# A change to a kernel

A Trainium2 kernel in raw Bass. Each change is traced through the code before it is run; then its result is given, and at the end why.

## The inputs

From the reference program:

~~~python
kernel_name = 'mk_adaln_ffn_d4_seqx_r8_61a915'
~~~

The reference program's inputs, by name, type and shape:

~~~text
x: float32 [64, 32, 128]
cond_1024: float32 [64, 128]
L0_cond_Wx: float32 [128, 128]
L0_cond_Wh: float32 [128, 128]
L0_cond_b: float32 [128]
L0_ffn_w_router: float32 [8, 128]
L0_ffn_W1: float32 [8, 512, 128]
L0_ffn_b1: float32 [8, 512]
L0_ffn_W2: float32 [8, 128, 512]
L0_ffn_b2: float32 [8, 128]
L0_ffn_Ws1: float32 [512, 128]
L0_ffn_bs1: float32 [512]
L0_ffn_Ws2: float32 [128, 512]
L0_ffn_bs2: float32 [128]
L1_cond_Wx: float32 [128, 512]
L1_cond_Wh: float32 [128, 512]
L1_cond_b: float32 [512]
L1_ffn_W_up: float32 [64, 1024]
L1_ffn_A_up: float32 [64, 64, 32]
L1_ffn_B_up: float32 [64, 64, 32]
L1_ffn_scale_up: float32 [1]
L1_ffn_bias_up: float32 [4096]
L1_ffn_W_down: float32 [64, 4096]
L1_ffn_A_down: float32 [64, 32, 64]
L1_ffn_B_down: float32 [64, 32, 64]
L1_ffn_scale_down: float32 [1]
L1_ffn_bias_down: float32 [1024]
L2_cond_W_f: float32 [128, 128]
L2_cond_b_f: float32 [128]
L2_cond_W_i: float32 [128, 128]
L2_cond_b_i: float32 [128]
L2_cond_W_h: float32 [128, 128]
L2_cond_b_h: float32 [128]
L2_ffn_router_w: float32 [8, 128]
L2_ffn_gate_w: float32 [8, 352, 128]
L2_ffn_up_w: float32 [8, 352, 128]
L2_ffn_down_w: float32 [8, 128, 352]
L3_cond_W_z: float32 [128, 128]
L3_cond_U_z: float32 [128, 128]
L3_cond_C_z: float32 [128, 128]
L3_cond_b_z: float32 [128]
L3_cond_W_r: float32 [128, 128]
L3_cond_U_r: float32 [128, 128]
L3_cond_C_r: float32 [128, 128]
L3_cond_b_r: float32 [128]
L3_cond_W: float32 [128, 128]
L3_cond_U: float32 [128, 128]
L3_cond_C: float32 [128, 128]
L3_cond_b: float32 [128]
L3_ffn_router_w: float32 [8, 128]
L3_ffn_router_bias: float32 [8]
L3_ffn_sw1: float32 [128, 256]
L3_ffn_sw3: float32 [128, 256]
L3_ffn_sw2: float32 [256, 128]
L3_ffn_ew1: float32 [8, 128, 128]
L3_ffn_ew2: float32 [8, 128, 128]
~~~

## The kernel

This version passes the check below. Parts that the changes do not touch are left out, as marked.

~~~python
from contextlib import ExitStack
import numpy as np
import concourse.bass as bass
from concourse import mybir
F32 = mybir.dt.float32
F32R = mybir.dt.float32r
BF16 = mybir.dt.bfloat16
U32 = mybir.dt.uint32
ACT = mybir.ActivationFunctionType
ALU = mybir.AluOpType
AX = mybir.AxisListType.X
P = 128
T = 32
N = 64
TOK = T * N
# ... lines 16 to 20 left out
def chain(eng, sem, start=0):
    count = [start]
    def link(ins):
        count[0] += 1
        ins.then_inc(sem, 1)
        eng.wait_ge(sem, count[0])
        return count[0]
    return link
class Memory:
    semaphores = None
    def __init__(self, nc, tag):
        self.nc, self.tag, self.ctx = nc, tag, ExitStack()
    def __enter__(self):
        self.ctx.__enter__()
        return self
    def __exit__(self, *a):
        return self.ctx.__exit__(*a)
    def sb(self, name, shape, dt=F32):
        return self.ctx.enter_context(self.nc.sbuf_tensor(f"{self.tag}_{name}", shape, dt))
    def ps(self, name, shape, dt=F32):
        return self.ctx.enter_context(self.nc.psum_tensor(f"{self.tag}_{name}", shape, dt))
    def sem(self, name):
        return Memory.semaphores.enter_context(self.nc.semaphore(f"{self.tag}_{name}"))
    def block(self):
        return self.ctx.enter_context(self.nc.Block())
def load_state(nc, x, d, S):
    with Memory(nc, "load") as m:
        s_in, s_zero, s_id = m.sem("in"), m.sem("zero"), m.sem("id")
        block = m.block()
        @block.sync
        def _(sp):
            sp.dma_start(x[:], d["xT"]).then_inc(s_in, 16)
            sp.dma_start(S["cond"][:], d["condT"]).then_inc(s_in, 16)
            sp.wait_ge(s_in, 32)
        @block.gpsimd
        def _(pool):
            pool.memset(S["ident"][:], 0.0).then_inc(s_zero, 1)
            pool.wait_ge(s_zero, 1)
            pool.affine_select(out=S["ident"][:], in_=S["ident"][:], compare_op=ALU.not_equal, fill=1.0,
                               base=0, pattern=[[-1, P]], channel_multiplier=1).then_inc(s_id, 1)
            pool.wait_ge(s_id, 1)
            pool.memset(S["zero"][:], 0.0).then_inc(s_zero, 1)
            for e in range(8):
                pool.memset(S["code"][:, e:e + 1], float(8 - e)).then_inc(s_zero, 1)
def store_state(nc, x, out):
    with Memory(nc, "store") as m:
        s_out = m.sem("out")
        block = m.block()
        @block.sync
        def _(sp):
            sp.dma_start(out, x[:]).then_inc(s_out, 16)
            sp.wait_ge(s_out, 16)
H2 = P // 2
def halves_product(nc, out, w, right, start, stop):
    for m in range(2):
        half = slice(m * H2, (m + 1) * H2)
        last = nc.tensor.matmul(out[half], w[:, half], right, start=start, stop=stop)
    return last
# ... lines 79 to 84 left out
def rnn(nc, x, h, d, S):
    with Memory(nc, "rnn") as m:
# ... lines 87 to 89 left out
        s_w, s_x, s_pre, s_h, s_copied = (m.sem(k) for k in ("w", "x", "pre", "h", "copied"))
        block = m.block()
        @block.sync
        def _(sp):
            sp.dma_start(wx[:], d["l0_wx"]).then_inc(s_w, 16)
            sp.dma_start(wh[:], d["l0_wh"]).then_inc(s_w, 16)
            sp.dma_start(b[:], d["l0_b"]).then_inc(s_w, 16)
        @block.vector
        def _(dve):
            for t in range(2):
                nc.vector.tensor_copy(xs[:, t, :], x[:, t, :]).then_inc(s_x, 1)
            nc.vector.tensor_copy(state[:, 0, :], S["cond"][:]).then_inc(s_copied, 1)
            def step(t, j, more):
                dve.wait_ge(s_h, t + 1)
                if more:
                    nc.vector.tensor_copy(xs[:, j, :], x[:, t + 2, :]).then_inc(s_x, 1)
                nc.vector.tensor_copy(h[:, t + 1, :], state[:, 1 - j, :]).then_inc(s_copied, 1)
            over_steps(dve, step)
        @block.tensor
        def _(pe):
            def input_part(t, j):
                pe.wait_ge(s_x, t + 1)
                halves_product(nc, pre[:, j, 0:N], wx, xs[:, j, :], True, False)
            pe.wait_ge(s_w, 48)
            input_part(0, 0)
            pe.wait_ge(s_copied, 1)
            halves_product(nc, pre[:, 0, 0:N], wh, state[:, 0, :], False, True).then_inc(s_pre, 1)
            def step(t, j, more):
                if more or j == 0:
                    input_part(t + 1, 1 - j)
                    pe.wait_ge(s_h, t + 1)
                    halves_product(nc, pre[:, 1 - j, 0:N], wh, state[:, 1 - j, :], False, True).then_inc(s_pre, 1)
            over_steps(pe, step)
        @block.scalar
        def _(act):
            act.wait_ge(s_w, 48)
            nc.scalar.activation(warm[:], b[:], ACT.Tanh)
            def step(t, j, more):
                act.wait_ge(s_pre, t + 1)
                act.wait_ge(s_copied, t + 1)
                nc.scalar.activation(state[:, 1 - j, :], pre[:, j, 0:N], ACT.Tanh, bias=b[:]).then_inc(s_h, 1)
            over_steps(act, step)
def lstm(nc, x, h, d, S, beside):
    I, FORGET, O, CAND = range(4)
    ORDER = (CAND, I, FORGET, O)
    with Memory(nc, "lstm") as m:
# ... lines 136 to 140 left out
        s_w, s_x, s_pre, s_gates, s_own, s_c, s_tc, s_h = (
            m.sem(k) for k in ("w", "x", "pre", "gates", "own", "c", "tc", "h"))
        sync_beside, gpsimd_beside = beside(m)
        block = m.block()
        @block.sync
        def _(sp):
            sp.dma_start(wx[:], d["l1_wx"]).then_inc(s_w, 16)
            sp.dma_start(wh[:], d["l1_wh"]).then_inc(s_w, 16)
            sp.dma_start(b[:], d["l1_b"]).then_inc(s_w, 16)
            sync_beside(sp)
        @block.gpsimd
        def _(pool):
            gpsimd_beside(pool)
# ... lines 154 to 173 left out
        def _(act):
            act.wait_ge(s_w, 48)
            nc.scalar.activation(warm[:], b[:], ACT.Sigmoid)
            def step(t, j, more):
                for n, k in enumerate(ORDER):
                    act.wait_ge(s_pre, t * 4 + n + 1)
                    nc.scalar.activation(gates[:, k, :], pre[:, j, k, 0:N], ACT.Tanh if k == CAND else ACT.Sigmoid,
                                         bias=b[:, k:k + 1]).then_inc(s_gates, 1)
                act.wait_ge(s_c, t + 2)
                nc.scalar.activation(tc[:], c[:], ACT.Tanh).then_inc(s_tc, 1)
            over_steps(act, step)
        @block.vector
        def _(dve):
            nc.vector.tensor_copy(state[:, 0, :], S["cond"][:]).then_inc(s_h, 1)
            for t in range(2):
                nc.vector.tensor_copy(xs[:, t, :], x[:, t, :]).then_inc(s_x, 1)
            nc.vector.memset(c[:], 0.0).then_inc(s_c, 1)
            dve.wait_ge(s_c, 1)
            def step(t, j, more):
                dve.wait_ge(s_gates, t * 4 + 2)
                nc.vector.tensor_tensor(ig[:], gates[:, I, :], gates[:, CAND, :], ALU.mult).then_inc(s_own, 1)
                dve.wait_ge(s_gates, t * 4 + 3)
                nc.vector.tensor_tensor(fc[:], gates[:, FORGET, :], c[:], ALU.mult).then_inc(s_own, 1)
                dve.wait_ge(s_own, t * 2 + 2)
                nc.vector.tensor_tensor(c[:], fc[:], ig[:], ALU.add).then_inc(s_c, 1)
                dve.wait_ge(s_gates, t * 4 + 4)
                if more:
                    nc.vector.tensor_copy(xs[:, j, :], x[:, t + 2, :]).then_inc(s_x, 1)
                dve.wait_ge(s_tc, t + 1)
                nc.vector.tensor_tensor(state[:, 1 - j, :], gates[:, O, :], tc[:], ALU.mult).then_inc(s_h, 1)
                dve.wait_ge(s_h, t + 2)
                nc.vector.tensor_copy(h[:, t + 1, :], state[:, 1 - j, :])
            over_steps(dve, step)
E64 = 64
TB = T // 8
BLK = TB * N // 4
BPT = 4
class Turns:
    COUNT = BLK // BPT
    def __init__(self, depth):
        self.depth = depth
    def run(self, eng, step):
        for s in range(4):
            step(s, s % 2)
        with eng.Fori(2, self.COUNT // 2) as i:
            for j in range(2):
                step(i * 2 + j, j)
        for s in range(self.COUNT, self.COUNT + self.depth):
            step(s, s % 2)
def live(v):
    return not isinstance(v, int) or 0 <= v < Turns.COUNT
# ... lines 225 to 251 stand in the diff
    for r in range(2):
        link(nc.vector.tensor_copy(halves[:, r, :], logits(r)))
        link(nc.vector.max(top[:, r, :], halves[:, r, :]))
        link(nc.vector.max_index(idx[:, r, :], top[:, r, :], halves[:, r, :]))
    link(nc.vector.tensor_copy(idxf[:], idx[:]))
# ... lines 257 to 263 stand in the diff
        halves = m.sb("halves", [P, 2, E64])
        pr = m.sb("pr", [P, 2, 2])
        diff = m.sb("diff", [P, 2, 2])
        NBK = 8 * BLK // cls
        pb = m.sb("pb", [P, NBK])
        top, idx, idxf = m.sb("top", [P, 2, 8]), m.sb("idx", [P, 2, 8], U32), m.sb("idxf", [P, 2, 8])
        hot = m.sb("hot", [P, 2, 2, P], BF16)
# ... lines 271 to 283 stand in the diff
                    dst = probs_dram.rearrange("c (b k) -> b c k", k=2)[r * BLK // 2:(r + 1) * BLK // 2, :, :]
                else:
                    dst = probs_dram.rearrange("c (b k) -> c b k", k=2)[r, :, :]
                sp.dma_start(dst, pr[:, r, :]).then_inc(s_dram, 16)
            sp.wait_ge(s_dram, 32)
            w = P // cls
            for c in range(cls):
# ... lines 291 to 298 stand in the diff
                        half = slice(E64 * n, E64 * (n + 1))
                        last = nc.tensor.matmul(bankL[half, r, 0:E64], left[:, half], right, **flags)
                    return last
                mats(pe, r, emit).then_inc(s_logits, 1)
            pe.wait_ge(s_hot, 1)
            for r in range(2):
                for k in range(2):
                    nc.tensor.transpose(psT[:, r, k, 0:P], hot[:, r, k, :], K["identb"][:]).then_inc(s_T, 1)
        @block.vector
        def _(dve):
            link = chain(dve, s_own)
            dve.wait_ge(s_logits, 2)
            pick_two(nc, (top, idx, idxf, hot), link, lambda r: bankL[:, r, 0:E64], K, halves)
            nc.vector.tensor_tensor(diff[:, :, 0:1], top[:, :, 0:1], top[:, :, 1:2], ALU.subtract).then_inc(s_hot, 1)
            nc.vector.tensor_tensor(diff[:, :, 1:2], top[:, :, 1:2], top[:, :, 0:1], ALU.subtract).then_inc(s_diff, 1)
            dve.wait_ge(s_T, 4)
            for r in range(2):
                for k in range(2):
                    src = psT[:, r, k, 0:P]
                    if cls == 4:
                        dst = hotT[:].rearrange("p c (b k) -> p k b c", k=2)[:, k, r * BLK // 2:(r + 1) * BLK // 2, :]
                        src = src.rearrange("p (b c) -> p b c", c=4)
                    else:
                        dst = hotT[:].rearrange("p c (b k) -> p c k b", k=2)[:, r, k, :]
                    nc.vector.tensor_copy(dst, src).then_inc(s_hotT, 1)
            dve.wait_ge(s_pb, 16 * cls)
            dve.wait_ge(s_sc, 16)
            link(nc.vector.tensor_scalar(pb[:] if cls == 4 else prob[:], pb[:], sc[:], None, ALU.mult))
            if cls == 4:
                for q in range(2):
                    link(nc.vector.tensor_scalar(prob[:, :, q], pb[:], K["half4"][:, q:q + 1], None, ALU.mult))
        @block.scalar
        def _(act):
            act.wait_ge(s_diff, 1)
            act.wait_ge(s_hot, 1)
            nc.scalar.activation(pr[:], diff[:], ACT.Sigmoid).then_inc(s_pr, 1)
def kron_gather(nc, tag, K, tabs, hotT, dst, cls):
    w = P // cls
    PER = P // w
    COLS = BANK // PER
    TURNS = 2048 // P
    with Memory(nc, tag) as m:
        hm = [m.sb(f"hm{j}", [P, 2, P], BF16) for j in range(2)]
        lo = [m.sb(f"lo{j}", [E64, 2, P], BF16) for j in range(2)]
        out = m.ps("out", [P, 2, 2, BANK])
        s_stage, s_pick, s_gotA, s_gotB = (m.sem(k) for k in ("stage", "pick", "gotA", "gotB"))
        block = m.block()
        def loop(eng, turn):
            for v in range(2):
# ... lines 348 to 352 left out
        def _(pool):
            def turn(v, j):
                freed(pool, s_pick, v)
                for t in range(2):
                    c = bass.ds(v * P, P)
                    nc.gpsimd.tensor_copy(hm[j][:, t, :], K["hm"][tabs[t]][:, c]).then_inc(s_stage, 1)
                    nc.gpsimd.tensor_copy(lo[j][:, t, :], K["lo"][tabs[t]][:, c]).then_inc(s_stage, 1)
            loop(pool, turn)
        @block.tensor
        def _(pe):
            def turn(v, j):
                pe.wait_ge(s_stage, v * 4 + 4)
                freed(pe, s_gotA, v)
                freed(pe, s_gotB, v)
                for t in range(2):
                    for o in range(PER):
                        for c in range(cls):
                            at = out[c * w:(c + 1) * w, j, t, o * COLS:(o + 1) * COLS]
                            nc.tensor.matmul(at, hm[j][:, t, o * w:(o + 1) * w], hotT[:, c, :], start=True, stop=False)
                            last = nc.tensor.matmul(at, lo[j][:, t, o * w:(o + 1) * w], hotT[0:E64, c, :], start=False, stop=True)
                last.then_inc(s_pick, 1)
            loop(pe, turn)
        def put(t, v):
            return dst[t][:].rearrange("p c o -> p o c")[:, bass.ds(v * PER, PER), :]
        @block.scalar
        def _(act):
            def turn(v, j):
                act.wait_ge(s_pick, v + 1)
                nc.scalar.copy(put(0, v), out[:, j, 0, :].rearrange("p (o c) -> p o c", o=PER)).then_inc(s_gotA, 1)
            loop(act, turn)
        @block.vector
        def _(dve):
            def turn(v, j):
                dve.wait_ge(s_pick, v + 1)
                nc.vector.tensor_copy(put(1, v), out[:, j, 1, :].rearrange("p (o c) -> p o c", o=PER)).then_inc(s_gotB, 1)
            loop(dve, turn)
def kron_up(nc, d, K, rows, GA, GB, prob, H):
    with Memory(nc, "up") as m:
# ... lines 391 to 399 left out
        s_b, s_xm, s_px, s_xd, s_pv, s_vd, s_ph, s_h, s_ga, s_gb = (
            m.sem(k) for k in ("b", "xm", "px", "xd", "pv", "vd", "ph", "h", "ga", "gb"))
        block = m.block()
# ... lines 403 to 405 left out
        def _(sp):
            sp.dma_start(bias[:], d["k_bias_up"]).then_inc(s_b, 16)
        @block.gpsimd
        def _(pool):
            def step(s, j):
                if live(s):
                    freed(pool, s_px, s)
                    nc.gpsimd.tensor_tensor(
                        xm[:, j, :, :].rearrange("p b (n q t) -> p (b n) q t", n=4, q=4),
                        rows[:, bass.ds(s * 32 * BPT, 32 * BPT)].rearrange("p (r o t) -> p r o t", o=1, t=8)
                        .to_broadcast([P, 4 * BPT, 4, 8]),
                        K["mq"][:, 0:32].rearrange("p (o q t) -> p o q t", o=1, q=4).to_broadcast([P, 4 * BPT, 4, 8]),
                        ALU.mult).then_inc(s_xm, 1)
            turns.run(pool, step)
        @block.tensor
        def _(pe):
            pe.wait_ge(s_b, 16)
            def step(s, j):
                if live(s):
                    pe.wait_ge(s_xm, s + 1)
                    freed(pe, s_xd, s)
                    for b in range(BPT):
                        for n in range(4):
                            row = slice(32 * n, 32 * (n + 1))
                            last = nc.tensor.matmul(px[row, j, b * 32:(b + 1) * 32], xm[:, j, b, row], K["fold"], start=True, stop=True)
                    last.then_inc(s_px, 1)
                v, i = s - 1, (j + 1) % 2
                if live(v):
# ... lines 434 to 436 left out
                    for b in range(BPT):
                        last = nc.tensor.matmul(pv[:, i, b * P:(b + 1) * P], xd[:, i, b, :], ga[:, i, b, :],
                                                start=True, stop=True)
                    last.then_inc(s_pv, 1)
                v = s - 2
                if live(v):
# ... lines 443 to 445 left out
                    nc.tensor.matmul(ph[:, j, :], K["ident"][:], bias[:], start=True, stop=False)
                    for b in range(BPT):
                        for q in range(2):
                            half = slice(E64 * q, E64 * (q + 1))
                            for k in range(2):
                                last = nc.tensor.matmul(ph[half, j, b * P:(b + 1) * P], gb[half, j, b, k * E64:(k + 1) * E64],
                                                        vd[half, j, b, k, :], start=False, stop=(b, k) == (BPT - 1, 1))
                    last.then_inc(s_ph, 1)
            turns.run(pe, step)
        @block.vector
        def _(dve):
            def step(s, j):
                if live(s):
                    dve.wait_ge(s_px, s + 1)
                    freed(dve, s_pv, s)
                    nc.vector.tensor_tensor(
                        xd[:, j, :, :].rearrange("p b (n j) -> p b n j", n=4),
                        px[:, j, 0:32 * BPT].rearrange("p (b o j) -> p b o j", b=BPT, o=1).to_broadcast([P, BPT, 4, 32]),
                        K["mn"].rearrange("p (o n j) -> p o n j", o=1, n=4).to_broadcast([P, BPT, 4, 32]),
                        ALU.mult).then_inc(s_xd, 1)
                v, i = s - 1, (j + 1) % 2
                if live(v):
                    dve.wait_ge(s_pv, v + 1)
                    freed(dve, s_ph, v)
                    nc.vector.tensor_tensor(
                        vd[:, i, :, :, :].rearrange("p b k (m o) -> p (b k) m o", m=2),
                        pv[:, i, :].rearrange("p (w m o) -> p w m o", w=W, m=1).to_broadcast([P, W, 2, E64]),
                        prob[:, bass.ds(v * W, W), :].rearrange("p k (m o) -> p k m o", o=1).to_broadcast([P, W, 2, E64]),
# ... lines 474 to 476 left out
        def _(act):
            nc.scalar.activation(warm[:], K["ident"][:, 0:1], ACT.Gelu)
            def step(s, j):
# ... lines 480 to 489 left out
                if live(v):
                    act.wait_ge(s_ph, v + 1)
                    nc.scalar.activation(H[:, bass.ds(v * BPT, BPT), :, :].rearrange("p b n o -> p (b n o)"), ph[:, j, :],
                                         ACT.Gelu).then_inc(s_h, 1)
            turns.run(act, step)
def kron_down(nc, d, K, zero, x, GA, GB, prob, H, y):
    with Memory(nc, "down") as m:
        hs = m.sb("hs", [P, 2, 2 * BPT, E64])
        vs = m.sb("vs", [P, 2, 4 * BPT, 32])
        ym = m.sb("ym", [P, 2, BPT, 4, 32])
        ga = m.sb("ga", [P, 2, 2 * BPT, E64])
        gb = m.sb("gb", [P, 2, 4 * BPT, 32])
        bias = m.sb("bias", [P, 8])
        pv, py, pr = m.ps("pv", [P, 2, BANK]), m.ps("py", [P, 2, BANK]), m.ps("pr", [P, 2, BANK])
        s_b, s_hs, s_pv, s_vs, s_py, s_ym, s_pr, s_y, s_x, s_ga, s_gb = (
            m.sem(k) for k in ("b", "hs", "pv", "vs", "py", "ym", "pr", "y", "x", "ga", "gb"))
        block = m.block()
# ... lines 507 to 509 left out
        def _(sp):
            sp.dma_start(bias[:], d["k_bias_down"]).then_inc(s_b, 16)
        @block.gpsimd
        def _(pool):
            def step(s, j):
                if live(s):
                    freed(pool, s_pv, s)
                    nc.gpsimd.tensor_tensor(
                        hs[:, j, :, :].rearrange("p w o -> p (w o)"),
                        H[:, bass.ds(s * BPT, BPT), :, :].rearrange("p b n o -> p (b n o)"),
                        zero[:].to_broadcast([P, 2 * BPT * E64]), ALU.add).then_inc(s_hs, 1)
            turns.run(pool, step)
        @block.tensor
        def _(pe):
            def step(s, j):
# ... lines 525 to 534 left out
                if live(third):
                    freed(pe, s_y, third)
                    pe.wait_ge(s_ym, third + 1)
                    for c in range(4):
                        last = nc.tensor.matmul(pr[c * 32:(c + 1) * 32, i, 0:32 * BPT], K["fold"],
                                                ym[:, i, :, :, :].rearrange("p b n (t c) -> p (b n t) c", c=4)[:, :, c],
                                                start=True, stop=True)
                    last.then_inc(s_pr, 1)
                if live(first):
                    for w in range(2 * BPT):
                        for n in range(2):
                            half = slice(E64 * n, E64 * (n + 1))
                            last = nc.tensor.matmul(pv[half, j, w * E64:(w + 1) * E64], hs[half, j, w, :], ga[half, j, w, :],
                                                    start=True, stop=True)
                    last.then_inc(s_pv, 1)
                if live(second):
                    for b in range(BPT):
                        for n in range(2):
                            for q in range(2):
                                half = slice(E64 * q, E64 * (q + 1))
                                at = E64 * n + 32 * q
                                for k in range(2):
                                    w = 4 * b + 2 * n + k
                                    last = nc.tensor.matmul(py[at:at + 32, i, b * 32:(b + 1) * 32], vs[half, i, w, :],
                                                            gb[half, i, w, :], start=(k == 0), stop=(k == 1))
                    last.then_inc(s_py, 1)
            turns.run(pe, step)
        @block.vector
        def _(dve):
            def step(s, j):
                if live(s):
                    dve.wait_ge(s_pv, s + 1)
                    freed(dve, s_py, s)
                    nc.vector.tensor_tensor(
                        vs[:, j, :, :], pv[:, j, :].rearrange("p (w o) -> p w o", w=W),
                        prob[:, bass.ds(s * W, W)].rearrange("p (k o) -> p k o", o=1).to_broadcast([P, W, 32]),
                        ALU.mult).then_inc(s_vs, 1)
                v, i = s - 1, (j + 1) % 2
                if live(v):
                    dve.wait_ge(s_py, v + 1)
                    freed(dve, s_pr, v)
                    nc.vector.tensor_tensor(
                        ym[:, i, :, :, :],
                        py[:, i, 0:32 * BPT].rearrange("p (b o j) -> p b o j", b=BPT, o=1).to_broadcast([P, BPT, 4, 32]),
                        K["mns"].rearrange("p (o c j) -> p o c j", o=1, c=4).to_broadcast([P, BPT, 4, 32]),
                        ALU.mult).then_inc(s_ym, 1)
            turns.run(dve, step)
            dve.wait_ge(s_y, Turns.COUNT)
            dve.wait_ge(s_b, 16)
            for tb in range(TB):
                v = y[:, tb * BANK:(tb + 1) * BANK].rearrange("p (n t) -> p t n", t=8)
                xs = x[:, tb * 8:(tb + 1) * 8, :]
                nc.vector.tensor_tensor(xs, xs, v, ALU.add).then_inc(s_x, 1)
            dve.wait_ge(s_x, TB)
            for tb in range(TB):
                xs = x[:, tb * 8:(tb + 1) * 8, :]
                nc.vector.tensor_tensor(xs, xs, bias[:].rearrange("p (t o) -> p t o", o=1).to_broadcast([P, 8, N]), ALU.add).then_inc(s_x, 1)
        @block.scalar
        def _(act):
            def step(s, j):
                if live(s):
                    freed(act, s_pv, s)
                    nc.scalar.copy(ga[:, j, :, :].rearrange("p w o -> p (w o)"),
                                   GA[:, bass.ds(s * W, W), :].rearrange("p c o -> p (c o)")).then_inc(s_ga, 1)
                    freed(act, s_py, s)
                    nc.scalar.copy(gb[:, j, :, :].rearrange("p w o -> p (w o)"),
                                   GB[:, bass.ds(s * W, W), :].rearrange("p c o -> p (c o)")).then_inc(s_gb, 1)
                v, i = s - 3, (j + 1) % 2
                if live(v):
                    act.wait_ge(s_pr, v + 1)
                    nc.scalar.copy(y[:, bass.ds(v * 32 * BPT, 32 * BPT)], pr[:, i, 0:32 * BPT]).then_inc(s_y, 1)
            turns.run(act, step)
def kron_moe(nc, x, h, d, S, scratch):
    with Memory(nc, "kron") as m:
        cst = m.sb("cst", [P, 800])
        K = {"ident": S["ident"], "identb": m.sb("identb", [P, P], BF16)}
        at = 0
        for k, n in (("mq", P), ("mn", P), ("mns", P), ("iota", P), ("fold", 32),
                     ("half4", 2)):
            K[k] = cst[:, at:at + n]
            at += n
        rows = m.sb("rows", [P, TOK])
        H = m.sb("H", [P, BLK, 2, E64])
        GA, GB = m.sb("GA", [P, 2 * BLK, E64]), m.sb("GB", [P, 2 * BLK, E64])
        hotT = m.sb("hotT4", [P, 4, 2 * BLK], BF16)
# ... lines 620 to 632 stand in the diff
                                wup[:, t8, :], start=(t8 == 0), stop=(t8 == 7))
                return last
# ... lines 635 to 662 stand in the diff
            for tb in range(TB):
                nc.vector.tensor_copy(rows[:, tb * BANK:(tb + 1) * BANK].rearrange("p (n t) -> p t n", t=8),
                                      h[:, 1 + tb * 8:1 + (tb + 1) * 8, :])
def gated_scan(nc, x, hid, d, S):
    C = TILE // T
    with Memory(nc, "scan") as m:
        w, b = m.sb("w", [P, 3, P]), m.sb("b", [P, 3])
        keep = m.sb("keep", [P, N, T])
        f, i_, cand, r = (m.sb(k, [P, N, T]) for k in ("f", "i", "cand", "r"))
        pre = m.ps("pre", [P, 3, 2, BANK])
        s_w, s_keep, s_pre, s_act, s_own, s_ratio, s_log, s_exp, s_diff, s_exp2 = (
            m.sem(k) for k in ("w", "keep", "pre", "act", "own", "ratio", "log", "exp", "diff", "exp2"))
        block = m.block()
        flat = lambda a: a[:].rearrange("p n t -> p (n t)")
        @block.sync
        def _(sp):
            sp.dma_start(w[:], d["l2_w"]).then_inc(s_w, 16)
            sp.dma_start(b[:], d["l2_b"]).then_inc(s_w, 16)
        @block.gpsimd
        def _(pool):
            pool.memset(keep[:], 1.0).then_inc(s_keep, 1)
            pool.wait_ge(s_keep, 1)
            pool.memset(keep[:, :, 0:1], 0.0).then_inc(s_keep, 1)
        @block.tensor
        def _(pe):
            pe.wait_ge(s_w, 32)
            for tile in range(NT):
                if tile >= 2:
                    pe.wait_ge(s_act, 3 * (tile - 1))
                for k in range(3):
                    nc.tensor.matmul(pre[:, k, tile % 2, :], w[:, k, :],
                                     x[:].rearrange("p t n -> p n t")[:, tile * C:(tile + 1) * C, :],
                                     start=True, stop=True).then_inc(s_pre, 1)
        @block.scalar
        def _(act):
            act.wait_ge(s_w, 32)
            for tile in range(NT):
                for k, (dst, fn) in enumerate(((f, ACT.Sigmoid), (i_, ACT.Sigmoid), (cand, ACT.Identity))):
                    act.wait_ge(s_pre, 3 * tile + k + 1)
                    nc.scalar.activation(flat(dst)[:, tile * TILE:(tile + 1) * TILE], pre[:, k, tile % 2, :], fn,
                                         bias=b[:, k:k + 1]).then_inc(s_act, 1)
            act.wait_ge(s_ratio, 1)
            nc.scalar.activation(flat(f), flat(f), ACT.Ln).then_inc(s_log, 1)
            act.wait_ge(s_diff, 1)
            nc.scalar.activation(flat(i_), flat(i_), ACT.Exp).then_inc(s_exp, 1)
            nc.scalar.activation(flat(f), flat(f), ACT.Exp).then_inc(s_exp, 1)
        @block.vector
        def _(dve):
# ... lines 711 to 722 left out
            link(nc.vector.tensor_tensor(i_[:, :, 1:T], r[:, :, T - 1:T].to_broadcast([P, N, T - 1]), r[:, :, 0:T - 1], ALU.subtract))
# ... lines 724 to 729 left out
def gru(nc, x, h, d, S):
    ZRC = ((1,), (0,), (2,))
    with Memory(nc, "gru") as m:
# ... lines 733 to 737 left out
        s_w, s_v, s_vid, s_x, s_pre, s_gate, s_rh, s_hh, s_own, s_h = (
            m.sem(k) for k in ("w", "v", "vid", "x", "pre", "gate", "rh", "hh", "own", "h"))
        block = m.block()
        @block.sync
        def _(sp):
            for dst, src in ((w, "l3_w"), (u, "l3_u"), (cv, "l3_c"), (b, "l3_b")):
                sp.dma_start(dst[:], d[src]).then_inc(s_w, 16)
# ... lines 745 to 774 left out
        def _(act):
            act.wait_ge(s_w, 64)
            nc.scalar.activation(warm[:], b[:], ACT.Sigmoid)
            def step(t, j, more):
                act.wait_ge(s_pre, t * 3 + 1)
                nc.scalar.activation(r[:], pre[:, j, 0, 0:N], ACT.Sigmoid).then_inc(s_gate, 1)
                act.wait_ge(s_pre, t * 3 + 2)
                nc.scalar.activation(keep[:], pre[:, j, 1, 0:N], ACT.Sigmoid, scale=-1.0).then_inc(s_gate, 1)
                nc.scalar.activation(z[:], pre[:, j, 1, 0:N], ACT.Sigmoid).then_inc(s_gate, 1)
                act.wait_ge(s_pre, t * 3 + 3)
                nc.scalar.activation(hh[:], pre[:, j, 2, 0:N], ACT.Tanh).then_inc(s_hh, 1)
            over_steps(act, step)
# ... lines 787 to 811 left out
def router(nc, tag, tokens, d, S, gates_dram, mode, EG):
    E = 8
    with Memory(nc, tag) as m:
# ... lines 815 to 822 left out
        s_w, s_logits, s_own, s_gates, s_gT, s_rows, s_out = (
            m.sem(k) for k in ("w", "logits", "own", "gates", "gT", "rows", "out"))
        s_in, s_exp = (m.sem("in"), m.sem("exp")) if mode != "argmax" else (None, None)
        nd = 2 if mode == "sigmoid" else 1
        block = m.block()
# ... lines 828 to 830 left out
        def _(sp):
            sp.dma_start(w[:], d[f"{tag}_w"]).then_inc(s_w, 16)
            if mode == "sigmoid":
                sp.dma_start(bias[:], d[f"{tag}_bias"]).then_inc(s_w, 16)
            sp.wait_ge(s_rows, NT)
            sp.dma_start(gates_dram, S["gates"][0:EG, :]).then_inc(s_out, 16)
            sp.wait_ge(s_out, 16)
        @block.tensor
        def _(pe):
            pe.wait_ge(s_w, 16 * nd)
            for g in range(G):
                last = nc.tensor.matmul(logits[:, g * E:(g + 1) * E], tokens(g), w[:], start=True, stop=True)
            last.then_inc(s_logits, 1)
            pe.wait_ge(s_gates, 1)
            for g in range(G):
                nc.tensor.transpose(gT[:, g // 4, (g % 4) * P:(g % 4 + 1) * P], gates[:, g, :], S["ident"][:]).then_inc(s_gT, 1)
        @block.scalar
        def _(act):
            if mode == "softmax":
                act.wait_ge(s_in, 1)
                nc.scalar.activation(v["value"][:], v["value"][:], ACT.Exp).then_inc(s_exp, 1)
            if mode == "sigmoid":
                act.wait_ge(s_in, 1)
                nc.scalar.activation(v["value"][:], v["value"][:], ACT.Sigmoid).then_inc(s_exp, 1)
            for k in range(NT):
                act.wait_ge(s_gT, 4 * (k + 1))
                nc.scalar.activation(S["gates"][0:EG, k * TILE:(k + 1) * TILE], gT[:, k, :], ACT.Copy).then_inc(s_rows, 1)
        @block.vector
        def _(dve):
# ... lines 860 to 870 left out
            if mode == "softmax":
                link(nc.vector.tensor_reduce(red["mx"][:], lg, AX, ALU.max))
                tt(value[:], lg, wide(red["mx"]), ALU.subtract).then_inc(s_in, 1)
# ... lines 874 to 890 left out
            if mode == "argmax":
                last = nc.vector.tensor_copy(out, v["one"][:])
            elif mode == "softmax":
                last = tt(out, v["one"][:], value[:], ALU.mult)
            else:
# ... lines 896 to 902 left out
                link(tt(value[:], value[:], v["two"][:], ALU.subtract))
                link(tt(value[:], value[:], wide(red["mx"]), ALU.mult))
                last = tt(out, value[:], v["two"][:], ALU.add)
            if EG > E:
                link(last)
                last = nc.vector.memset(gates[:, :, E:EG], 1.0)
            last.then_inc(s_gates, 1)
def experts(nc, tag, tokens, resid, result, d, S, gates_dram, *, E, chunks, kind, act_fn, wcols, shared=None, bufs=2,
# ... lines 911 to 913 left out
    F = sum(w for _, w in chunks)
# ... lines 915 to 919 left out
    with Memory(nc, tag) as m:
# ... lines 921 to 936 left out
        s_up, s_act, s_mul, s_high, s_hid, s_down, s_whi, s_wsplit, s_xsplit = (
            m.sem(k) for k in ("up", "act", "mul", "high", "hid", "down", "whi", "wsplit", "xsplit"))
        s_b2 = m.sem("b2") if b2 is not None else None
        s_sw, s_swsplit = (m.sem("sw"), m.sem("swsplit")) if shared else (None, None)
        s_masked = m.sem("masked") if glu else None
        s_w = [m.sem(f"w{i}") for i in range(bufs)]
        SH = shared["units"] if shared else 0
        TURNS = (E - 1) // bufs if E > 2 * bufs else 0
        UPB = 2 if glu or shared else 4
        block = m.block()
# ... lines 947 to 962 left out
        def _(sp):
            if shared:
                sp.dma_start(sw[:], d[f"{tag}_sw"]).then_inc(s_sw, 16)
            def fetch(e, j):
                sp.dma_start(w[j][:], d[f"{tag}_wp"][e, :, :]).then_inc(s_w[j], 16)
                sp.dma_start(gate[j][:], gates_dram[e, :, :].to_broadcast([P, TOK])).then_inc(s_w[j], 16)
            fetch(0, 0)
            if b2 is not None:
                sp.dma_start(b2[:], d[f"{tag}_b2"]).then_inc(s_b2, 16)
            for j in range(1, bufs):
                fetch(j, j)
            if TURNS > 1:
                with sp.Fori(1, TURNS) as i:
                    for j in range(bufs):
                        sp.wait_ge(s_down, NT + SH + ((i - 1) * bufs + j + 1) * U)
                        fetch(i * bufs + j, j)
            for e in range(bufs * max(TURNS, 1), E):
                sp.wait_ge(s_down, NT + SH + (e - bufs + 1) * U)
                fetch(e, e % bufs)
        @block.gpsimd
        def _(pool):
            if shared:
# ... lines 985 to 987 left out
                nc.gpsimd.tensor_tensor(swlo[:], sw[:], swhi[:].bitcast(F32), ALU.subtract).then_inc(s_swsplit, 1)
            if glu:
                pool.wait_ge(s_xsplit, NT + 1)
            def run(base, i, j, is_last):
# ... lines 992 to 995 left out
                nc.gpsimd.tensor_tensor(wlo[j][:], w[j][:, 0:WMM], whi[j][:].bitcast(F32), ALU.subtract).then_inc(s_wsplit, 1)
                if glu:
                    for tile in range(NT):
                        for dst, src in ((xhi, thi), (xlo, tlo)):
                            nc.gpsimd.tensor_tensor(dst[:, j, tile, :], src[:, tile, :].bitcast(F32),
# ... lines 1001 to 1003 left out
        def _(pe):
# ... lines 1005 to 1018 left out
            if shared:
                pe.wait_ge(s_swsplit, 2)
                H = shared["nch"] * P
                for u in range(SH + SKEW):
                    if u < SH:
# ... lines 1024 to 1026 left out
                        for bank, col in ((u % 2, c * P), (2 + u % 2, H + c * P)):
                            last = product(up[:, bank, :], (swhi[:, col:col + P], swlo[:, col:col + P]),
                                           (thi[:, tile, :], tlo[:, tile, :]), True, True)
                        last.then_inc(s_up, 1)
                    if u >= SKEW:
                        v = u - SKEW
                        tile, c = v // shared["nch"], v % shared["nch"]
                        col = 2 * H + c * P
# ... lines 1035 to 1037 left out
            def up_step(base, i, j, u):
# ... lines 1039 to 1044 left out
                if glu:
# ... lines 1046 to 1049 left out
                    last = product(up[0:fw, 2 + u % 2, :], (whi[j][:, F + f0:F + f0 + fw], wlo[j][:, F + f0:F + f0 + fw]),
                                   rhs, True, True)
                else:
                    last = product(up[0:fw, u % UPB, :], (whi[j][:, f0:f0 + fw], wlo[j][:, f0:f0 + fw]),
                                   (thi[:, tile, :], tlo[:, tile, :]), True, True)
                last.then_inc(s_up, 1)
# ... lines 1056 to 1100 left out
        def _(dve):
            def low(n, b, fw):
                dve.wait_ge(s_high, n + 1)
                nc.vector.tensor_tensor(hlo[0:fw, b, :], hb[0:fw, b, :], hhi[0:fw, b, :].bitcast(F32),
                                        ALU.subtract).then_inc(s_hid, 1)
# ... lines 1106 to 1108 left out
            for k in range(NT):
                last = nc.vector.tensor_tensor(tlo[:, k, :], tokens(k), thi[:, k, :].bitcast(F32), ALU.subtract)
            last.then_inc(s_xsplit, 1)
# ... lines 1112 to 1138 left out
def build(nc, d, out, scratch, probs_up, probs_down, layers):
    with ExitStack() as x_ctx, ExitStack() as Memory.semaphores:
        sb = lambda name, shape: x_ctx.enter_context(nc.sbuf_tensor(name, shape, F32))
        x = sb("x", [P, T, N])
        h = sb("h", [P, T + 1, N])
        S = {"cond": sb("cond", [P, N]), "ident": sb("ident", [P, P]), "zero": sb("zero", [P, 1]), "code": sb("code", [P, 8]),
# ... lines 1145 to 1151 left out
        if 0 in layers:
            rnn(nc, x, h, d, S)
            router(nc, "r0", h_group, d, S, scratch[:, 0, :], "softmax", 9)
            experts(nc, "e0", h_tile, x_tile, "scaled", d, S, scratch, E=9,
# ... lines 1156 to 1158 left out
        if 2 in layers:
            hid = h[:, 1:, :].rearrange("p t n -> p (t n)").rearrange("p (n t) -> p n t", n=N)
            gated_scan(nc, x, hid, d, S)
            router(nc, "r2", h_group, d, S, scratch[0:8, 0, :], "argmax", 8)
            C = TILE // T
            xn = lambda k: x[:].rearrange("p t n -> p n t")[:, k * C:(k + 1) * C, :]
            experts(nc, "e2", h_tile, xn, xn, d, S, scratch, E=8,
                    chunks=[(0, 128), (128, 128), (256, 96)], kind="glu", act_fn=ACT.Silu, wcols=2 * 352 + 3 * P,
                    out_view=lambda a: a.rearrange("p (n t) -> p n t", t=T))
        if 3 in layers:
            gru(nc, x, h, d, S)
            router(nc, "r3", h_group, d, S, scratch[0:8, 0, :], "sigmoid", 8)
            experts(nc, "e3", h_tile, x_tile, x_tile, d, S, scratch, E=8, chunks=[(0, 128)], kind="gelu",
                    act_fn=ACT.Gelu, wcols=2 * P, shared={"cols": 3 * 2 * P, "nch": 2, "units": 2 * NT}, bufs=4)
        store_state(nc, x, out)
def lay_out(i):
# ... lines 1175 to 1203 left out
    tab = (i["L1_ffn_A_up"].reshape(64, 64, 8, 4).transpose(0, 1, 3, 2), i["L1_ffn_B_up"],
           i["L1_ffn_A_down"], i["L1_ffn_B_down"])
    a["k_tab"] = np.stack([cat([v.reshape(64, 2048)] * 2) for v in tab])
    a["k_wup"] = i["L1_ffn_W_up"].reshape(64, 8, P).transpose(2, 1, 0)
    a["k_wdown"] = cat([i["L1_ffn_W_down"].reshape(64, 64, 64).transpose(2, 1, 0)] * 2)
# ... lines 1209 to 1211 left out
    a["k_scale_down"] = np.broadcast_to(i["L1_ffn_scale_down"][None], (P, 1))
    a["k_cst"] = patterns()
# ... lines 1214 to 1225 left out
def kernel(**inputs):
# ... lines 1227 to 1232 left out
    scratch = nc.dram_tensor("gate_rows", (9, 1, TOK), F32, kind="Internal").ap()
    probs_up = nc.dram_tensor("probs_up", (4, 2 * BLK), F32, kind="Internal").ap()
    probs_down = nc.dram_tensor("probs_down", (2, 4 * BLK), F32, kind="Internal").ap()
    build(nc, d, out, scratch, probs_up, probs_down, LAYERS)
    r = run(nc, [{"in_" + k: v for k, v in arrays.items()}], core_ids=[0])
    return np.ascontiguousarray(np.transpose(r.results[0]["out_x"], (2, 1, 0)))
~~~

## The check

Each version is built for the chip and then run in the instruction-level simulator with its race detector on. The run must end, and the outputs must be finite and agree with the reference within bounds. A version can fail by a data race, a semaphore race, a deadlock, NaN or inf, wrong values, a read of memory that it has not written, or a refusal by the build. The simulator fills memory that was never written with NaN and refuses most reads of bytes that still belong to an earlier tile. The race detector takes semaphore waits and drains, with what follows from them, as order. Queue order serves between TensorE's matmuls and transposes, except in the row-tile case below; on another engine it does not order a compute instruction's write after an earlier compute instruction's read, whatever the distance. It also counts as data races, when nothing orders them, two engines on one PSUM bank and 32-partition quadrant, reads included; two matmuls from different row tiles of one tiling mode into one bank and quadrant; and two Pool instructions in which different Q7 cores both read or both write the same 16 partitions, the cores being counted from each operand's start partition. A wait on an engine's compute instruction covers its earlier compute instructions. Most reads of SBUF or PSUM bytes last written under another tensor's name are refused, padding included.

## Change 1, to the kernel above

~~~diff
--- before.py
+++ after.py
@@ -225,27 +225,32 @@
 def freed(eng, sem, v):
     if not isinstance(v, int) or v >= 2:
         eng.wait_ge(sem, v - 1)
-def split_tables(m, d, K, space):
+def split_tables(m, d, K, space, constants):
     nc = m.nc
     tab = [space[:, i * 2048:(i + 1) * 2048] for i in range(4)]
-    mid = [m.sb(f"mid{i}", [P, 2048], BF16) for i in range(4)]
+    mid = [m.sb(f"mid{i}", [P, 2048], BF16) for i in range(2)]
     s_in = [m.sem(f"table{i}") for i in range(2)]
-    s_split, s_mid = m.sem("split"), m.sem("mid")
+    s_split, s_mid, s_const = m.sem("split"), m.sem("mid"), m.sem("const")
     def sync(sp):
         for i in range(4):
             sp.dma_start(tab[i], d["k_tab"][i]).then_inc(s_in[i // 2], 16)
+        for dst, key in constants:
+            sp.dma_start(dst, d[key]).then_inc(s_const, 16)
         for i in range(4):
             sp.wait_ge(s_split, 4 * i + 3)
-            sp.dma_start(K["hm"][i][E64:P, :], mid[i][E64:P, :]).then_inc(s_mid, 16)
+            sp.dma_start(K["hm"][i][E64:P, :], mid[i % 2][E64:P, :]).then_inc(s_mid, 16)
         sp.wait_ge(s_mid, 64)
+        sp.wait_ge(s_const, 16 * len(constants))
     def gpsimd(pool):
         link = chain(pool, s_split)
         for i in range(4):
             pool.wait_ge(s_in[i // 2], 32)
             link(nc.gpsimd.tensor_copy(K["hm"][i][:], tab[i]))
             link(nc.gpsimd.tensor_tensor(tab[i], tab[i], K["hm"][i][:], ALU.subtract))
-            link(nc.gpsimd.tensor_copy(mid[i][:], tab[i]))
-            link(nc.gpsimd.tensor_tensor(K["lo"][i][:], tab[i][0:E64, :], mid[i][0:E64, :], ALU.subtract))
+            if i >= 2:
+                pool.wait_ge(s_mid, 16 * (i - 1))
+            link(nc.gpsimd.tensor_copy(mid[i % 2][:], tab[i]))
+            link(nc.gpsimd.tensor_tensor(K["lo"][i][:], tab[i][0:E64, :], mid[i % 2][0:E64, :], ALU.subtract))
     return sync, gpsimd
 def pick_two(nc, pick, link, logits, K, halves):
     top, idx, idxf, hot = pick
@@ -257,7 +262,7 @@
     for r in range(2):
         for k in range(2):
             link(nc.vector.tensor_scalar(hot[:, r, k, :], K["iota"], idxf[:, r, k:k + 1], None, ALU.is_equal))
-def kron_route(nc, tag, mats, d, K, hotT, prob, probs_dram, cls, scale_key, fetch=None):
+def kron_route(nc, tag, mats, d, K, hotT, prob, probs_dram, cls, scale_key):
     with Memory(nc, tag) as m:
         bankL = m.ps("logits", [P, 2, BANK])
         psT = m.ps("hotT", [P, 2, 2, 2 * BANK], BF16)
@@ -271,13 +276,10 @@
         sc = m.sb("sc", [P, 1])
         s_logits, s_own, s_hot, s_T, s_diff, s_pr, s_dram, s_pb, s_sc, s_hotT = (
             m.sem(k) for k in ("logits", "own", "hot", "T", "diff", "pr", "dram", "pb", "sc", "hotT"))
-        s_fetch = m.sem("fetch") if fetch else None
         block = m.block()
         @block.sync
         def _(sp):
             sp.dma_start(sc[:], d[scale_key]).then_inc(s_sc, 16)
-            if fetch:
-                sp.dma_start(fetch[0][:], d[fetch[1]]).then_inc(s_fetch, 16)
             sp.wait_ge(s_pr, 1)
             for r in range(2):
                 if cls == 4:
@@ -291,8 +293,6 @@
                 sp.dma_start(pb[c * w:(c + 1) * w, :], probs_dram[c:c + 1, :].to_broadcast([w, NBK])).then_inc(s_pb, 16)
         @block.tensor
         def _(pe):
-            if fetch:
-                pe.wait_ge(s_fetch, 16)
             for r in range(2):
                 def emit(left, right, **flags):
                     for n in range(2):
@@ -620,13 +620,16 @@
         hotT2 = m.sb("hotT2", [P, 2, 4 * BLK], BF16)
         prob = m.sb("prob4", [P, 2 * BLK, 2])
         prob2 = m.sb("prob2", [P, 4 * BLK])
+        wdown = m.sb("wdown", [P, E64, E64])
         down = [(m.sb(f"hm{i}", [P, 2048], BF16), m.sb(f"lo{i}", [E64, 2048], BF16)) for i in (2, 3)]
         with Memory(nc, "kup") as q:
             up = [(q.sb(f"hm{i}", [P, 2048], BF16), q.sb(f"lo{i}", [E64, 2048], BF16)) for i in (0, 1)]
             K["hm"], K["lo"] = zip(*(up + down))
             wup = q.sb("wup", [P, 8, E64])
-            lstm(nc, x, h, d, S, lambda m: split_tables(m, d, K, H[:].rearrange("p b q o -> p (b q o)")))
-            kron_start(nc, d, K, S, h, rows, cst, at, wup)
+            lstm(nc, x, h, d, S, lambda m: split_tables(
+                m, d, K, H[:].rearrange("p b q o -> p (b q o)"),
+                ((cst[:, 0:at], "k_cst"), (wup[:], "k_wup"), (wdown[:], "k_wdown"))))
+            kron_start(nc, K, S, h, rows)
             def mats_up(pe, r, emit):
                 for t8 in range(8):
                     last = emit(rows[:].rearrange("p (r t) -> p r t", t=8)[:, r * P:(r + 1) * P, t8],
@@ -635,28 +638,20 @@
             kron_route(nc, "ru", mats_up, d, K, hotT, prob, scratch[0], 4, "k_scale_up")
             kron_gather(nc, "gu", K, (0, 1), hotT, (GA, GB), 4)
         kron_up(nc, d, K, rows, GA, GB, prob, H)
-        with Memory(nc, "kdn") as q:
-            wdown = q.sb("wdown", [P, E64, E64])
-            def mats_down(pe, r, emit):
-                half = slice(E64 * r, E64 * (r + 1))
-                for o in range(E64):
-                    last = emit(H[half, :, :, o].rearrange("p b n -> p (b n)"), wdown[half, o, :],
-                                start=(o == 0), stop=(o == E64 - 1))
-                return last
-            kron_route(nc, "rd", mats_down, d, K, hotT2, prob2, scratch[1], 2, "k_scale_down", (wdown, "k_wdown"))
+        def mats_down(pe, r, emit):
+            half = slice(E64 * r, E64 * (r + 1))
+            for o in range(E64):
+                last = emit(H[half, :, :, o].rearrange("p b n -> p (b n)"), wdown[half, o, :],
+                            start=(o == 0), stop=(o == E64 - 1))
+            return last
+        kron_route(nc, "rd", mats_down, d, K, hotT2, prob2, scratch[1], 2, "k_scale_down")
         GAd = GA[:].rearrange("p c o -> p (c o)").rearrange("p (c o) -> p c o", o=32)
         GBd = GB[:].rearrange("p c o -> p (c o)").rearrange("p (c o) -> p c o", o=32)
         kron_gather(nc, "gd", K, (3, 2), hotT2, (GAd, GBd), 2)
         kron_down(nc, d, K, S["zero"], x, GAd, GBd, prob2, H, rows)
-def kron_start(nc, d, K, S, h, rows, cst, width, wup):
+def kron_start(nc, K, S, h, rows):
     with Memory(nc, "kstart") as q:
-        s_c = q.sem("c")
         block = q.block()
-        @block.sync
-        def _(sp):
-            sp.dma_start(cst[:, 0:width], d["k_cst"]).then_inc(s_c, 16)
-            sp.dma_start(wup[:], d["k_wup"]).then_inc(s_c, 16)
-            sp.wait_ge(s_c, 32)
         @block.vector
         def _(dve):
             nc.vector.tensor_copy(K["identb"][:], S["ident"][:])
~~~

### Trace

1. Hunks in order.
   - `split_tables`: gains `constants`; `mid` goes from four to two bf16 `[P, 2048]` buffers, indexed `i % 2`; a new semaphore `const`; three more loads; a new Pool wait on `s_mid` for i >= 2.
   - `kron_route`: loses `fetch`, its DMA on `s_fetch` and TensorE's wait on it.
   - `kron_moe`: `wdown` moves out of "kdn" to the outer scope; the lstm `beside` now loads `cst`, `wup` and `wdown`; "kdn" disappears.
   - `kron_start`: loses its sync block, `s_c` and its wait for 32.

2. Space, per partition. BLK = 4*64/4 = 64.
   - Outer: x 8192, h 8448, cond 256, ident 512, zero and code about 36. The gate rows on line 1145 are not printed; 2048 fp32 columns would be 8192. About 25.6 KB in all.
   - Kron: cst 3200, identb 256, rows 8192, H, GA and GB 3*32768, hotT and hotT2 2048, prob and prob2 2048, wdown 16384, down 16384. That is 146816.
   - kup: 16384 + 2048 = 18432.
   - lstm: mid 2*4096 = 8192, and its own tiles about 7 KB.
   - The lstm sum is about 206 KB against about 208 KiB, so 6 to 7 KB remain. Growth against the passing code there is +16384 - 8192 = 8192.
   - `kron_up` gains 16384 over before: about 172.5 KB plus roughly 26.6 KB for its tiles and bias, near 199 KB. The remaining phases are smaller. No overflow is shown by the printed lines.

3. Constants: who writes them before the first read? `cst[:, 0:at]` has at = 4*128 + 32 + 2 = 546, the same width as the removed DMA. `wup` and `wdown` take the same sources as before. Each of the three adds 16 to `s_const`, and `sp.wait_ge(s_const, 16 * len(constants))` waits for 48, the full total, so no mixture of partial counts can meet it early. The first readers are in `kron_route` "ru" and "rd", in later blocks. The removed `s_c` and `s_fetch` waits are therefore replaced. All bytes are written under the tensors' own names, and `wdown` no longer reuses freed bytes.

4. `kron_start` without a sync block: the vector copy of ident into `identb` needs no constant from `cst`, and `rows` is made from `h`. Neither depended on `s_c`. Closed.

5. Could the new wait deadlock? Pool at i=2 waits `s_mid` for `16 * (2 - 1)` = 16. Sync needs `s_split` >= 3 for DMA 0 and >= 7 for DMA 1. Pool has brought `s_split` to 8 after i=1 and to 10 before the wait at i=2. Both DMAs can thus be issued. At i=3 the wait is for 32; DMA 2 needs 11, reached in i=2. Sync's last wait on `s_mid`, 64, has four DMAs. There is no cycle.

6. Reuse of `mid[0]` and `mid[1]` by Pool itself. `link` waits on `s_split` after each instruction. The copy into `mid[0]` at i=2 comes after the subtract that read `mid[0][0:E64]` at i=0 (count 4). Pool against Pool is ordered. The other reader is the DMA out of `mid[0][E64:P]`, which now needs the new wait.

7. Does `s_mid` >= 16 prove that DMA 0 has finished reading `mid[0]`? The sync lines are:
   `sp.wait_ge(s_split, 4 * i + 3)`
   `sp.dma_start(K["hm"][i][E64:P, :], mid[i % 2][E64:P, :]).then_inc(s_mid, 16)`
   There is no wait on `s_mid` between turns.
   - i=0: `s_split` = 3, DMA 0 issued, reads `mid[0]`.
   - i=1: `s_split` = 7, DMA 1 issued, reads `mid[1]`, on the same semaphore. Nothing makes sync or Pool wait for DMA 0 first.
   - Pool at i=2 has `s_split` = 10 and waits for `s_mid` >= 16. Up to 32 increments may be under way by then.

8. Is the count per DMA or per engine? The Trainium skill, in DMA: Bandwidth & Descriptors, says a DMA's engines finish independently and post their own increments, and that with two DMAs in flight on one semaphore the wait for the earlier one can pass through the later one's increments. It asks for one semaphore per in-flight slot. The same page says completion is not FIFO per issuing engine. So 16 can be, for instance, 10 from DMA 0 and 6 from DMA 1, and the value does not name which DMA is done. Time spent in Pool's large copies makes this unlikely in practice, but it is no ordering.

9. i=3 repeats it: Pool waits for 32 while DMA 2, released at `s_split` = 11, may already be adding to the same semaphore. The total over DMAs 0 to 2 is 48, so 32 does not identify DMAs 0 and 1.

10. Was this present before? With four `mid` buffers the only wait on `s_mid` was for 64, the sum of all four, met only by all increments. The loads use `s_in[i // 2]` with a wait for 32, also a full total. The partial waits for 16 and 32 are new.

11. Consequence after the wait: `tensor_copy(mid[i % 2][:], tab[i])` could overwrite `mid[0][E64:P]` while DMA 0 still reads it, a data race behind the ambiguous wait. Values would come out right in an ordinary schedule.

12. Other uses: DMA i writes `K["hm"][i][E64:P]` after count 4i+3, beyond the Pool read of `hm[i]` at count 4i+2. `lo[i]` reads the lower half of `mid`, beside a DMA that only reads. Operands are SBUF on Pool, as before. Nothing fails here.

13. Weighing: space, constants and progress hold. The earliest fault lies at Pool's wait for `s_mid` >= 16, which increments of two unordered DMAs can meet. The overwriting of `mid[0]` comes one instruction later as a consequence. The forecast is a semaphore race, with the data race on `mid` as the next possible label.

Verdict before the run: it fails with a semaphore race (chance of passing: 8 in 100).

### Result

The version failed with a semaphore race.

~~~text
SemaphoreRace: Pool (I-1568) waits for semaphore $140 lstm_mid >= 16, which can be met by SP (I-1533) (incremented it to 16) and also by SP (I-1535) (incremented it to 32): on hardware the wait may pass after either.
~~~

## Trying a fix

Steps 7 to 9 found it: the message's `lstm_mid >= 16` is Pool's wait at i=2, and its two SP increments, to 16 and to 32, fit DMAs 0 and 1. A repair can give each `mid` buffer its own count, which also cures i=3.

~~~diff
--- before.py
+++ after.py
@@ -231,5 +231,6 @@
     mid = [m.sb(f"mid{i}", [P, 2048], BF16) for i in range(2)]
     s_in = [m.sem(f"table{i}") for i in range(2)]
-    s_split, s_mid, s_const = m.sem("split"), m.sem("mid"), m.sem("const")
+    s_split, s_const = m.sem("split"), m.sem("const")
+    s_mid = [m.sem(f"moved{i}") for i in range(2)]
     def sync(sp):
         for i in range(4):
@@ -239,6 +240,7 @@
         for i in range(4):
             sp.wait_ge(s_split, 4 * i + 3)
-            sp.dma_start(K["hm"][i][E64:P, :], mid[i % 2][E64:P, :]).then_inc(s_mid, 16)
-        sp.wait_ge(s_mid, 64)
+            sp.dma_start(K["hm"][i][E64:P, :], mid[i % 2][E64:P, :]).then_inc(s_mid[i % 2], 16)
+        for i in range(2):
+            sp.wait_ge(s_mid[i], 32)
         sp.wait_ge(s_const, 16 * len(constants))
     def gpsimd(pool):
@@ -249,5 +251,5 @@
             link(nc.gpsimd.tensor_tensor(tab[i], tab[i], K["hm"][i][:], ALU.subtract))
             if i >= 2:
-                pool.wait_ge(s_mid, 16 * (i - 1))
+                pool.wait_ge(s_mid[i % 2], 16)
             link(nc.gpsimd.tensor_copy(mid[i % 2][:], tab[i]))
             link(nc.gpsimd.tensor_tensor(K["lo"][i][:], tab[i][0:E64, :], mid[i % 2][0:E64, :], ALU.subtract))
~~~

Each semaphore now counts DMAs out of one buffer. DMA 2 needs `s_split` at 11, which Pool reaches only after its wait for 16 on `s_mid[0]`; DMA 3 follows the wait on `s_mid[1]` likewise. The closing waits for 32 are full totals. One semaphore is added, while the change removed `s_c` and `s_fetch`, so the count equals the passing version's. The main remaining risk is in the phases after the lstm, since the build was already done before the race report. Chance of passing: 92 in 100.

The patched version passed the check.

The run confirms the repair: a count for each `mid` buffer cures the fault, and the closing waits keep full totals. It bears out space in the lstm phase and the run of the remaining phases. Nothing of the change is given up: DMAs 0 and 1 may still overlap. In the forecast's semaphore count, the change also added `s_const`; two removed and two added still make the total equal. The patched version was not run on a chip.

## Why change 1 failed

A wait for at least a count identifies a DMA only if every increment it did not count is ordered after the wait, or after the increments it counted. The message shows the rule at work, and the Trainium skill's DMA page asks for one semaphore per in-flight slot. Before the change, four buffers needed no reuse wait, and the only wait on `s_mid` was the full 64.

A chip is exposed too: Pool may overwrite `mid[0][E64:P]` while DMA 0 reads it, putting wrong rows in `K["hm"][0]` (not run).

The trace in hindsight. Steps 7 and 8 decided it, and step 9 rightly extended it to i=3. The space figure in step 2 rested on left-out lstm and up tiles; the patched version keeps all those buffers and passes, which settles that doubt, along with the constants and progress of steps 3 to 5. "Values would come out right in an ordinary schedule" in step 11 and the unlikelihood in step 8 are guesses that no run tested. The possible data race on `mid` is closed in the patched version, where each wait covers the DMA that read the reused buffer.

To carry over. When a wait for an intermediate count is to show that certain DMAs are done, check that every increment it does not count is ordered after the wait, or after the increments it counts; a final wait for the full total does not have this problem.
